# A change to a kernel

A Trainium2 kernel in raw Bass. Each change is traced through the code before it is run; then its result is given, and at the end why.

## The inputs

From the reference program:

~~~python
kernel_name = 'mk_adj_preln_d2_adj_r2_14fe14'
_drawn_inputs = setup_inputs
def setup_inputs(seed: int=0):
    np.random.seed(seed)
    _w = jnp.asarray
    def _rec_inputs():
        import jax
        import jax.numpy as jnp
        _gk = jax.random.key(seed)
        x = 7.22e-05 + 1 * jax.random.normal(jax.random.fold_in(_gk, 1), (8, 2048, 128), jnp.float32)
        _a = jax.random.bernoulli(jax.random.fold_in(_gk, 2), 0.0078125, (2048, 2048))
        _a = jnp.logical_or(_a, jnp.swapaxes(_a, -1, -2))
        _a = jnp.logical_or(_a, jnp.eye(2048, dtype=bool))
        _af = _a.astype(jnp.float32)
        _af = _af * jax.random.uniform(jax.random.fold_in(_gk, 3), (2048, 2048), jnp.float32, 0.05, 0.119748)
        adj = _af
        return (x, adj)
    x, adj = _rec_inputs()
    def _L0_gnn_setup():
        import jax, jax.numpy as jnp
        import numpy as np
        B, N, F_IN, F_OUT = (8, 2048, 128, 128)
        key = jax.random.key(seed)
        k1, k2, k3 = jax.random.split(key, 3)
        H = jax.random.normal(k1, (B, N, F_IN), dtype=jnp.float32)
        W = jax.random.normal(k2, (F_IN, F_OUT), dtype=jnp.float32) * (1.0 / np.sqrt(F_IN))
        A = jax.random.normal(k3, (N, N), dtype=jnp.float32) * (1.414 * np.sqrt(2.0 / (N + N)))
        return {'H': H, 'W': W, 'A': A}
    _L0_gnn_all = _L0_gnn_setup()
    _L0_gnn_in = {k: v for k, v in _L0_gnn_all.items() if k in ('W',)}
    del _L0_gnn_all
    def _L1_gnn_setup():
        import jax, jax.numpy as jnp
        import numpy as np
        B, J, F_IN, F_OUT = (8192, 17, 128, 128)
        key = jax.random.key(seed)
        k1, k2, k3, k4 = jax.random.split(key, 4)
        gain = 1.414
        bound = gain * np.sqrt(6.0 / (F_IN + F_OUT))
        W = jax.random.uniform(k2, (3, F_IN, F_OUT), dtype=jnp.float32, minval=-bound, maxval=bound)
        stdv = 1.0 / np.sqrt(F_OUT)
        bias = jax.random.uniform(k4, (F_OUT,), dtype=jnp.float32, minval=-stdv, maxval=stdv)
        return {'x': jax.random.normal(k1, (B, J, F_IN), dtype=jnp.float32), 'W': W, 'adj': jax.random.uniform(k3, (J, J), dtype=jnp.float32), 'bias': bias}
    _L1_gnn_all = _L1_gnn_setup()
    _L1_gnn_in = {k: v for k, v in _L1_gnn_all.items() if k in ('W', 'bias')}
    del _L1_gnn_all
    return {'x': x, 'adj': adj, 'L0_gnn_W': _L0_gnn_in['W'], 'L1_gnn_W': _L1_gnn_in['W'], 'L1_gnn_bias': _L1_gnn_in['bias']}
def setup_inputs(seed=0):
    import zlib
    import numpy as np
    out = dict(_drawn_inputs(seed))
    spreads = {}
    factors = {}
    for name, (base, spread) in spreads.items():
        noise = np.random.default_rng([zlib.crc32(name.encode()), seed]).standard_normal(out[name].shape)
        drawn = base * np.exp(spread * noise) if base else spread * noise
        out[name] = jnp.asarray(drawn.astype(out[name].dtype))
    for name, factor in factors.items():
        out[name] = (out[name] * factor).astype(out[name].dtype)
    return out
~~~

## The kernel

This version passes the check below. Parts that the changes do not touch are left out, as marked.

~~~python
import numpy as np
from contextlib import ExitStack
import concourse.bass as bass
from concourse import mybir
F32 = mybir.dt.float32
F32R = mybir.dt.float32r
ALU = mybir.AluOpType
ACT = mybir.ActivationFunctionType
AX = mybir.AxisListType
P = 128
B, N, F = 8, 2048, 128
NB = N // P
HB = B // 2
W = HB * F
NQ = 4
Q = N // NQ
EPS = 1e-5
L1 = 2 * NB
LAST = 4 * NB
class Step:
    def __init__(self, i, c):
        self.i, self.c = i, c
    def of(self, mul, add):
        return mul * self.c + add if self.i is None else self.i * (2 * mul) + (mul * self.c + add)
    def pair(self, shift, mul):
        k = mul * ((self.c + shift) // 2)
        return k if self.i is None else self.i * mul + k
def wait(eng, sem, value):
    if isinstance(value, int) and value <= 0:
        return
    eng.wait_ge(sem, value)
# ... lines 32 to 36 left out
    def single(*steps):
        for c in steps:
            body(Step(None, c))
# ... lines 40 to 48 left out
def build(nc, x, adj, w_l0, w_l1, bias, out):
    s_dram = nc.dram_tensor("s_dram", (NB, P, N), F32, kind="Internal").ap()
    at_dram = nc.dram_tensor("at_dram", (NB, P, N + P), F32, kind="Internal").ap()
    t_dram = nc.dram_tensor("t_dram", (L1, P, W), F32, kind="Internal").ap()
    g_dram = nc.dram_tensor("g_dram", (L1, P, 2 * W), F32, kind="Internal").ap()
    xv = x.rearrange("(h b) (n p) f -> h n p b f", b=HB, p=P)
    ov = out.rearrange("(h b) (n p) f -> h n p b f", b=HB, p=P)
    rows_v = adj.rearrange("(n p) m -> n p m", p=P)
    cols_v = adj.rearrange("(j p) (n c) -> n p j c", p=P, c=P)
    ctx = ExitStack()
    with ctx:
        def sb(name, shape, dt=F32, at=ctx):
            return at.enter_context(nc.sbuf_tensor(name, shape, dt))
        def sems(*names):
            return [ctx.enter_context(nc.semaphore(n)) for n in names]
        def many(name, n):
            return [ctx.enter_context(nc.semaphore(f"{name}{k}")) for k in range(n)]
        class Norm:
            def __init__(self, n, at=ctx):
                self.st, self.mv = sb(n + "_st", [P, HB, 6], at=at), sb(n + "_mv", [P, HB, 2], at=at)
                self.ve, self.rs, self.nm = (sb(n + k, [P, HB], at=at) for k in ("_ve", "_rs", "_nm"))
        with ExitStack() as sums:
            colacc = sb("colacc", [P, (NB - 1) * P], at=sums)
        Xh = sb("Xh", [P, NB, W], F32R)
        with ExitStack() as early:
            hst = sb("hst", [P, NB, W], at=early)
            rowb = sb("rowb", [P, 3, N], at=early)
            colb = sb("colb", [P, 3, N], at=early)
            sring = sb("sring", [P, 4, 4 * P], at=early)
            drow = sb("drow", [P, NB, NQ], at=early)
            n0s = [Norm("n0", early), Norm("n1", early)]
        Xl = sb("Xl", [P, NB, W], F32R)
# ... lines 81 to 84 left out
        C = sb("C", [P, NQ, Q])
        with ExitStack() as layer0:
            R = sb("R", [P, NQ, Q], at=layer0)
# ... lines 88 to 92 left out
        AT = sb("AT", [P, 2, N + P])
# ... lines 94 to 103 left out
        ident = sb("ident", [P, P])
        dmid = sb("dmid", [P, P])
        scal = sb("scal", [P, 4, NB])
# ... lines 107 to 109 left out
        mhalf, half = sb("mhalf", [P, NB]), sb("half", [P, NB])
        d1, d2 = sb("d1", [P, NB]), sb("d2", [P, NB])
        dsafe = sb("dsafe", [P, NB])
        ne, npn = Norm("ne"), Norm("np")
        psAcc = ctx.enter_context(nc.psum_tensor("psAcc", [P, 2, W], F32))
        psA = ctx.enter_context(nc.psum_tensor("psA", [P, 2, 4 * P], F32))
        psZ = ctx.enter_context(nc.psum_tensor("psZ", [P, W], F32))
        psW = ctx.enter_context(nc.psum_tensor("psW", [P, W], F32))
        psG = ctx.enter_context(nc.psum_tensor("psG", [P, 2, 512], F32))
        psD = psW[:, 0:NB]
        ld_row, ld_col = many("ld_row", 3), many("ld_col", 3)
        ld_x0 = many("ld_x0_", NB)
        ld_c, ld_r, st_s = many("ld_c", NQ), many("ld_r", NQ), many("st_s", NQ)
        st_at, st_t, ld_t, st_o = many("st_at", 2), many("st_t", 2), many("ld_t", 2), many("st_o", 2)
        ld_w, ld_diag, ld_bias, ld_xe, ld_xp, st_g, ld_g2, ld_lx = sems(
            "ld_w", "ld_diag", "ld_bias", "ld_xe", "ld_xp", "st_g", "ld_g2", "ld_lx")
        const0, ident_ok, whi_ok, wlo_ok, d_zero = sems("const0", "ident_ok", "whi_ok", "wlo_ok", "d_zero")
        p0T, p0S, p0R, p0C, p0D = sems("p0T", "p0S", "p0R", "p0C", "p0D")
        s0_st, s0_mv, s0_ve, s0_rs, s0_nm, s0_h = sems("s0_st", "s0_mv", "s0_ve", "s0_rs", "s0_nm", "s0_h")
        d_sums, d_sum, d_none, d_safe, d_inv, d_sq, d_ok = sems(
            "d_sums", "d_sum", "d_none", "d_safe", "d_inv", "d_sq", "d_ok")
        rT, S_ok, at_ok, lhi, llo, used = sems("rT", "S_ok", "at_ok", "lhi", "llo", "used")
        mk_c, mk_s, mk_ok = sems("mk_c", "mk_s", "mk_ok")
        prep_hi, prep_lo, gpre_lo = sems("prep_hi", "prep_lo", "gpre_lo")
        t0, t0hi, t0lo, w0_ok, hw0 = sems("t0", "t0hi", "t0lo", "w0_ok", "hw0")
# ... lines 135 to 139 left out
        p_st, p_mv, p_ve, p_rs, p_nm, p_h = sems("p_st", "p_mv", "p_ve", "p_rs", "p_nm", "p_h")
        lxh_ok, lxl_ok, g2h_ok, g2l_ok, slot_hi, slot_lo, acc1, o_ok = sems(
            "lxh_ok", "lxl_ok", "g2h_ok", "g2l_ok", "slot_hi", "slot_lo", "acc1", "o_ok")
        CH0 = [(k, g) for k in range(NB) for g in range(k // 4 + 1)]
        BELOW0 = [max(0, min(4, k - 4 * g)) for k, g in CH0]
        ADDS0 = [0]
        for w in BELOW0:
            ADDS0.append(ADDS0[-1] + (1 if w else 0))
        FIRST0 = [CH0.index((k, 0)) for k in range(NB)] + [len(CH0)]
        def stages(k):
            return (0, 1) if k == 0 else (k + 1,) if k < NB // 2 else (k + 1, k + 2) if k == NB // 2 else (k + 2,)
        def half_of(c):
            return (Xh, Xl) if (c // NB) % 2 == 0 else (Yh, Yl)
        T0 = [(yTh, yTl), (hTh, hTl)]
        def blocks(ap):
            return ap.rearrange("p (b f) -> p b f", f=F)
        def strip(dram, s, back, q=None):
            a = dram[bass.ds(s.of(1, -back), 1)].rearrange("o p m -> (o p) m")
            return a if q is None else a[:, q * Q:(q + 1) * Q]
        def step_wait(eng, sem, value):
            eng.wait_ge(const0, 1)
            wait(eng, sem, value)
        block = ctx.enter_context(nc.Block())
        @block.sync
        def _(sp):
            x1w = x1[:, 0, :]
            sp.dma_start(x1w[:, 0:F], w_l0).then_inc(ld_w, 16)
            sp.dma_start(x1w[:, F:4 * F].rearrange("p (k o) -> p k o", k=3),
                         w_l1.rearrange("k f o -> f k o")).then_inc(ld_w, 16)
            def load0(k):
                for m in stages(k):
                    if m < NB:
                        sp.dma_start(blocks(hst[:, m, :]), xv[0, m]).then_inc(ld_x0[m], 16)
                if k >= 3:
                    sp.wait_ge(p0S, FIRST0[k - 2])
                sp.dma_start(rowb[:, k % 3, 0:(k + 1) * P], rows_v[k, :, 0:(k + 1) * P]).then_inc(ld_row[k % 3], 16)
                if k:
                    sp.dma_start(colb[:, k % 3, 0:k * P].rearrange("p (j c) -> p j c", c=P),
                                 cols_v[k, :, 0:k, :]).then_inc(ld_col[k % 3], 16)
            def load_next(s, q):
                if s.c < NB:
                    step_wait(sp, rT, s.of(4, q - 3))
                    sp.dma_start(R[:, q, :], rows_v[bass.ds(s.of(1, 0), 1)].rearrange("o p m -> (o p) m")
                                 [:, q * Q:(q + 1) * Q]).then_inc(ld_r[q], 16)
                step_wait(sp, llo, s.of(4, q - 3))
                if 1 <= s.c <= NB:
                    step_wait(sp, st_s[q], s.of(16, 0))
                if s.c < NB:
                    src = cols_v[bass.ds(s.of(1, 0), 1), :, 4 * q:4 * q + 4, :].rearrange("o p j c -> (o p) j c")
                    sp.dma_start(C[:, q, :].rearrange("p (j c) -> p j c", c=P), src).then_inc(ld_c[q], 16)
                elif s.c < L1:
                    if s.c == NB:
                        sp.wait_ge(st_s[q], 16 * NB)
                    sp.dma_start(C[:, q, :], strip(s_dram, s, NB, q)).then_inc(ld_c[q], 16)
                else:
                    if s.c == L1:
                        for p in range(2):
                            sp.wait_ge(st_at[p], 16 * NB // 2)
                    back = L1 if s.c < L1 + NB else L1 + NB
                    sp.dma_start(C[:, q, :], strip(at_dram, s, back, q)).then_inc(ld_c[q], 16)
            for k in range(NB):
                load0(k)
            for q in range(NQ):
                load_next(Step(None, 0), q)
            sp.dma_start(scal[:, 3, :], bass.AP(adj.tensor, 0, [[N + 1, P], [(N + 1) * P, NB]]),
                         allow_slow_non_contiguous=True).then_inc(ld_diag, 16)
            sp.dma_start(biasb[:, :], bias.partition_broadcast(P)).then_inc(ld_bias, 16)
            sp.dma_start(blocks(xp[:, :]), xv[1, 0]).then_inc(ld_xp, 16)
            for q in range(NQ - 1):
# ... lines 209 to 265 left out
            def load_lx(s):
                back = L1 if s.c < L1 + NB else L1 + NB
                sp.dma_start(lx[:, :], strip(at_dram, s, back)[:, N:N + P]).then_inc(ld_lx, 16)
# ... lines 269 to 289 left out
        def _(pe):
            mm = nc.tensor.matmul
            pe.wait_ge(ident_ok, 2)
            pe.wait_ge(const0, 3)
            pe.wait_ge(d_zero, 2)
            def column_sums():
                pe.wait_ge(p0C, ADDS0[-1] + 1)
                for j in range(NB - 1):
                    last = mm(psD[:, j:j + 1], colacc[:, j * P:(j + 1) * P], ones[:, :], start=True, stop=True)
                last.then_inc(p0D, 1)
            def by_W0(dst, hi, lo):
                for b in range(HB):
                    f = slice(b * F, (b + 1) * F)
                    mm(dst[:, f], hi[:, f], Wh[:, 0:F], start=True, stop=False)
                    mm(dst[:, f], hi[:, f], Wl[:, 0:F], start=False, stop=False)
                    last = mm(dst[:, f], lo[:, f], Wh[:, 0:F], start=False, stop=True)
                return last
            def turn0(m):
                pe.wait_ge(s0_h, m + 1)
                wait(pe, t0hi, m - 1)
                wait(pe, t0lo, m - 1)
                for b in range(HB):
                    f = slice(b * F, (b + 1) * F)
                    last = nc.tensor.transpose(psAcc[:, m % 2, f], hst[:, m, f], ident[:, :])
                last.then_inc(t0, 1)
            def times_W0(m):
                if m == 0:
                    pe.wait_ge(wlo_ok, 1)
                pe.wait_ge(t0hi, m + 1)
                pe.wait_ge(t0lo, m + 1)
                wait(pe, hw0, m - 1)
                hi, lo = T0[m % 2]
                by_W0(psG[:, m % 2, :], hi, lo).then_inc(w0_ok, 1)
            def rows_T(s, q):
                wait(pe, ld_r[q], s.of(16, 16))
                wait(pe, at_ok, s.of(4, q - 1))
                for j in range(4):
                    last = nc.tensor.transpose(psA[:, q % 2, j * P:(j + 1) * P], R[:, q, j * P:(j + 1) * P], ident[:, :])
                last.then_inc(rT, 1)
            for n, (k, g) in enumerate(CH0):
                if g == 0:
                    pe.wait_ge(ld_row[k % 3], 16 * (k // 3 + 1))
                    if k:
                        pe.wait_ge(ld_col[k % 3], 16 * (k // 3 + (1 if k % 3 else 0)))
                if n >= 2:
                    pe.wait_ge(p0S, n - 1)
                for j in range(4 * g, min(4 * g + 4, k + 1)):
                    src = rowb[:, k % 3, j * P:(j + 1) * P] if j == k else colb[:, k % 3, j * P:(j + 1) * P]
                    last = nc.tensor.transpose(psA[:, n % 2, (j - 4 * g) * P:(j - 4 * g + 1) * P], src, ident[:, :])
                last.then_inc(p0T, 1)
                if g == k // 4:
                    for m in stages(k):
                        if m >= 4:
                            times_W0(m - 4)
                        if m >= 2:
                            turn0(m - 2)
            for q in range(2):
                pe.wait_ge(p0S, len(CH0) - 1 + q)
                rows_T(Step(None, 0), q)
            times_W0(NB - 2)
            rows_T(Step(None, 0), 2)
            column_sums()
            rows_T(Step(None, 0), 3)
            times_W0(NB - 1)
            def turn(src, sem):
                for b in range(HB):
                    last = nc.tensor.transpose(psZ[:, b * F:(b + 1) * F], src[:, b * F:(b + 1) * F], ident[:, :])
                last.then_inc(sem, 1)
            def finish(t, k):
                c = t.c
                if k == 3 and 1 <= c <= NB:
                    if c == 1:
                        pe.wait_ge(d_ok, 1)
                    wait(pe, yThi, t.of(1, 0))
                    wait(pe, yTlo, t.of(1, 0))
                    wait(pe, prep_hi, t.of(1, NB - 1))
                    wait(pe, prep_lo, t.of(1, NB - 1))
                    by_W0(psW[:, :], yTh, yTl).then_inc(yw_ok, 1)
                if k == 7 and 2 <= c < L1 + 2:
                    wait(pe, h2_ok, t.of(1, -1))
                    if c <= NB:
                        wait(pe, yThi, t.of(1, 0))
                        wait(pe, yTlo, t.of(1, 0))
                    wait(pe, hThi, t.of(1, -2))
                    wait(pe, hTlo, t.of(1, -2))
                    turn(h2, hT)
                if k == 11 and c < NB:
                    wait(pe, p_h, t.of(1, 1))
                    if c >= 2:
                        wait(pe, hThi, t.of(1, -1))
                        wait(pe, hTlo, t.of(1, -1))
                    else:
                        wait(pe, yThi, t.of(1, 0))
                        wait(pe, yTlo, t.of(1, 0))
                    turn(xp, yT)
                if k in (11, 14) and 2 <= c < L1 + 2:
                    if k == 11:
                        wait(pe, hThi, t.of(1, -1))
                        wait(pe, hTlo, t.of(1, -1))
                    for b in ((0, 1) if k == 11 else (2, 3)):
                        f = slice(b * F, (b + 1) * F)
                        wait(pe, gev, t.of(4, -8 + b - 1))
                        mm(psG[:, b % 2, 0:3 * F], hTh[:, f], Wh[:, F:4 * F], start=True, stop=False)
                        mm(psG[:, b % 2, 0:3 * F], hTh[:, f], Wl[:, F:4 * F], start=False, stop=False)
                        mm(psG[:, b % 2, 0:3 * F], hTl[:, f], Wh[:, F:4 * F], start=False, stop=True).then_inc(g_ok, 1)
            def body(t):
# ... lines 396 to 407 left out
                for q in range(NQ):
                    wait(pe, lhi, t.of(4, q + 1))
                    wait(pe, llo, t.of(4, q + 1))
                    for j in range(4):
                        k = 4 * q + j
                        lh, ll = Lh[:, q, j * P:(j + 1) * P], Ll[:, q, j * P:(j + 1) * P]
                        if c % NB == 0:
                            pe.wait_ge(prep_hi, c + k + 1)
                            if c < L1:
                                pe.wait_ge(prep_lo, c + k + 1)
                            else:
                                pe.wait_ge(gpre_lo, c - L1 + k + 1)
                        mm(acc, lh, rh[:, k, :], start=k == 0, stop=False)
                        mm(acc, lh, rl[:, k, :], start=False, stop=False)
                        mm(acc, ll, rh[:, k, :], start=False, stop=c < L1 and k == NB - 1).then_inc(used, 1)
                        finish(t, k)
                    if c < NB - 1:
                        rows_T(Step(t.i, c + 1), q)
# ... lines 426 to 435 left out
        def _(act):
            A = nc.scalar.activation
            act.wait_ge(ld_w, 32)
            A(Wh[:, :], x1[:, 0, :], ACT.Copy).then_inc(whi_ok, 1)
            act.wait_ge(const0, 3)
            def h0(n):
                act.wait_ge(s0_nm, n + 1)
                n0 = n0s[n % 2]
                for b in range(HB):
                    f = slice(b * F, (b + 1) * F)
                    last = A(hst[:, n, f], hst[:, n, f], ACT.Relu, bias=n0.nm[:, b:b + 1], scale=n0.rs[:, b:b + 1])
                last.then_inc(s0_h, 1)
            def turned0(m):
                act.wait_ge(t0, m + 1)
                wait(act, w0_ok, m - 1)
                A(T0[m % 2][0][:, :], psAcc[:, m % 2, :], ACT.Copy).then_inc(t0hi, 1)
            def got_W0(m):
                act.wait_ge(w0_ok, m + 1)
                A(hst[:, m, :], psG[:, m % 2, :], ACT.Copy).then_inc(hw0, 1)
            def copy_T(s, q):
                wait(act, rT, s.of(4, q + 1))
                if q == 0:
                    wait(act, st_at[s.c % 2], s.pair(0, 16))
                A(AT[:, s.c % 2, q * Q:(q + 1) * Q], psA[:, q % 2, :], ACT.Copy).then_inc(at_ok, 1)
            def split_hi(s, q):
                if s.c < NB:
                    wait(act, S_ok, s.of(4, q + 1))
                else:
                    wait(act, ld_c[q], s.of(16, 16))
                if s.c:
                    wait(act, used, s.of(16, -16 + 4 * q + 4))
                A(Lh[:, q, :], C[:, q, :], ACT.Relu if s.c < L1 else ACT.Copy).then_inc(lhi, 1)
                if s.c < NB:
                    act.dma_start(strip(s_dram, s, 0, q), C[:, q, :]).then_inc(st_s[q], 16)
            for n, (k, g) in enumerate(CH0):
                w = min(4, k + 1 - 4 * g) * P
                act.wait_ge(p0S, n + 1)
                A(sring[:, n % 4, 0:w], sring[:, n % 4, 0:w], ACT.Relu, accum_out=drow[:, k, g:g + 1]).then_inc(p0R, 1)
                if g == k // 4:
                    for m in stages(k):
                        if 1 <= m <= NB:
                            h0(m - 1)
                        if m >= 2:
                            turned0(m - 2)
                        if m >= 4:
                            got_W0(m - 4)
            copy_T(Step(None, 0), 0)
            copy_T(Step(None, 0), 1)
            split_hi(Step(None, 0), 0)
            copy_T(Step(None, 0), 2)
            got_W0(NB - 2)
            copy_T(Step(None, 0), 3)
            got_W0(NB - 1)
            for q in range(1, NQ):
                split_hi(Step(None, 0), q)
            for n in range(NB):
                act.wait_ge(d_inv, n // 4 + 1)
                act.wait_ge(hw0, n + 1)
                A(Xh[:, n, :], hst[:, n, :], ACT.Copy, scale=scal[:, 0, n:n + 1]).then_inc(prep_hi, 1)
            def gev_out(t, b):
                wait(act, tev, t.of(4, -8 + b + 1))
                if b == 0:
                    wait(act, st_g, t.of(16, -32))
                A(g12[:, :, b * F:(b + 1) * F],
                  psG[:, b % 2, F:3 * F].rearrange("p (k f) -> p k f", k=2), ACT.Copy).then_inc(gev, 1)
            def body(t):
                c = t.c
# ... lines 503 to 586 left out
        def _(dve):
            V = nc.vector
            def stats(nrm, src, st, mv, ve, seen):
                for b in range(HB):
                    last = V.bn_stats(nrm.st[:, b, :], src[:, b * F:(b + 1) * F])
                last.then_inc(st, 1)
                step_wait(dve, st, seen)
                for b in range(HB):
                    last = V.bn_aggr(nrm.mv[:, b, :], nrm.st[:, b, :])
                last.then_inc(mv, 1)
                wait(dve, mv, seen)
                V.tensor_scalar(nrm.ve[:, :], nrm.mv[:, :, 1], EPS, None, ALU.add).then_inc(ve, 1)
            def neg_mean(nrm, sem):
                V.scalar_tensor_tensor(out=nrm.nm[:, :], in0=nrm.mv[:, :, 0], scalar=-1.0, in1=nrm.rs[:, :],
                                       op0=ALU.mult, op1=ALU.mult).then_inc(sem, 1)
            def sum_T(s, q):
                wait(dve, at_ok, s.of(4, q + 1))
                wait(dve, ld_c[q], s.of(16, 16))
                V.tensor_tensor(C[:, q, :], AT[:, s.c % 2, q * Q:(q + 1) * Q], C[:, q, :], ALU.add).then_inc(S_ok, 1)
            def split_lo(s, q):
                wait(dve, lhi, s.of(4, q + 1))
                if s.c < L1:
                    V.scalar_tensor_tensor(out=Ll[:, q, :], in0=C[:, q, :], scalar=0.0, in1=Lh[:, q, :].bitcast(F32),
                                           op0=ALU.max, op1=ALU.subtract).then_inc(llo, 1)
                else:
                    V.tensor_tensor(Ll[:, q, :], C[:, q, :], Lh[:, q, :].bitcast(F32), ALU.subtract).then_inc(llo, 1)
# ... lines 613 to 615 left out
            dve.wait_ge(whi_ok, 1)
            V.tensor_tensor(Wl[:, :], x1[:, 0, :], Wh[:, :].bitcast(F32), ALU.subtract).then_inc(wlo_ok, 1)
            dve.wait_ge(d_zero, 2)
            def mean0(n):
                dve.wait_ge(s0_rs, n + 1)
                neg_mean(n0s[n % 2], s0_nm)
            def low0(m):
                dve.wait_ge(t0hi, m + 1)
                wait(dve, w0_ok, m - 1)
                hi, lo = T0[m % 2]
                V.tensor_tensor(lo[:, :], psAcc[:, m % 2, :], hi[:, :].bitcast(F32), ALU.subtract).then_inc(t0lo, 1)
            for n, (k, g) in enumerate(CH0):
                w = min(4, k + 1 - 4 * g) * P
                dve.wait_ge(p0T, n + 1)
                if n >= 4:
                    dve.wait_ge(p0R, n - 3)
                    wait(dve, p0C, ADDS0[n - 3] + 1)
                V.tensor_tensor(sring[:, n % 4, 0:w], psA[:, n % 2, 0:w], rowb[:, k % 3, 4 * g * P:4 * g * P + w],
                                ALU.add).then_inc(p0S, 1)
                if g == k // 4:
                    for m in stages(k):
                        if 1 <= m <= NB:
                            mean0(m - 1)
                        if m < NB:
                            wait(dve, s0_h, m - 1)
                            dve.wait_ge(ld_x0[m], 16)
                            stats(n0s[m % 2], hst[:, m, :], s0_st, s0_mv, s0_ve, m + 1)
                        if m >= 3:
                            low0(m - 3)
            low0(NB - 1)
            sum_T(Step(None, 0), 0)
            dve.wait_ge(p0R, len(CH0))
            V.reduce_sum(d2[:, :], drow[:, :, :], axis=AX.X).then_inc(d_sums, 1)
            dve.wait_ge(d_sums, 1)
            dve.wait_ge(p0D, 1)
            V.tensor_tensor(d1[:, :], psD[:, :], d2[:, :], ALU.add).then_inc(d_sum, 1)
            dve.wait_ge(d_sum, 1)
            V.tensor_scalar(d2[:, :], d1[:, :], 0.0, None, ALU.is_le).then_inc(d_none, 1)
            dve.wait_ge(d_none, 1)
            V.scalar_tensor_tensor(out=dsafe[:, :], in0=d1[:, :], scalar=0.5, in1=d2[:, :],
                                   op0=ALU.mult, op1=ALU.add).then_inc(d_safe, 1)
            for q in range(1, NQ):
                sum_T(Step(None, 0), q)
                split_lo(Step(None, 0), q - 1)
            split_lo(Step(None, 0), NQ - 1)
            for n in range(NB):
                dve.wait_ge(prep_hi, n + 1)
                V.scalar_tensor_tensor(out=Xl[:, n, :], in0=hst[:, n, :], scalar=scal[:, 0, n:n + 1],
                                       in1=Xh[:, n, :].bitcast(F32), op0=ALU.mult, op1=ALU.subtract).then_inc(prep_lo, 1)
            dve.wait_ge(d_inv, NQ)
            V.scalar_tensor_tensor(out=scal[:, 1, :], in0=scal[:, 0, :], scalar=-0.5, in1=scal[:, 0, :],
                                   op0=ALU.mult, op1=ALU.mult).then_inc(d_ok, 1)
            V.tensor_tensor(scal[:, 2, :], dsafe[:, :], scal[:, 0, :], ALU.mult).then_inc(d_sq, 1)
            dve.wait_ge(ld_diag, 16)
            dve.wait_ge(d_sq, 1)
# ... lines 671 to 772 left out
        def _(pool):
            G = nc.gpsimd
# ... lines 775 to 778 left out
            G.affine_select(out=ident[:, :], in_=ident[:, :], compare_op=ALU.not_equal, fill=1.0,
                            base=0, pattern=[[-1, P]], channel_multiplier=1).then_inc(ident_ok, 1)
            pool.wait_ge(const0, 3)
            G.memset(colacc[:, :], 0.0).then_inc(p0C, 1)
            def power(out, base, exponent):
                return G.tensor_tensor(out=out, in0=base, in1=exponent, op=ALU.pow)
            added = {}
            for n, (k, g) in enumerate(CH0):
                if BELOW0[n]:
                    w = BELOW0[n] * P
                    pool.wait_ge(p0R, n + 1)
                    pool.wait_ge(p0C, added.get(g, 1))
                    G.tensor_tensor(out=colacc[:, 4 * g * P:4 * g * P + w], in0=colacc[:, 4 * g * P:4 * g * P + w],
                                    in1=sring[:, n % 4, 0:w], op=ALU.add).then_inc(p0C, 1)
                    added[g] = ADDS0[n + 1] + 1
                if g == k // 4:
                    for m in stages(k):
                        if m < NB:
                            pool.wait_ge(s0_ve, m + 1)
                            power(n0s[m % 2].rs[:, :], n0s[m % 2].ve[:, :], mhalf[:, 0:HB]).then_inc(s0_rs, 1)
            pool.wait_ge(d_safe, 1)
            for i in range(0, NB, 4):
                power(scal[:, 0, i:i + 4], dsafe[:, i:i + 4], mhalf[:, 0:4]).then_inc(d_inv, 1)
            def masks(s):
                p = s.c % 2
                wait(pool, S_ok, s.of(4, 4))
                at = AT[:, p, :].rearrange("p (j c) -> p j c", c=P)
                if not isinstance(s.of(1, 0), int) or s.c:
                    step_wait(pool, mk_ok, s.of(1, 0))
                G.tensor_copy(dmid[:, :].rearrange("p (o c) -> p o c", o=1), at[:, bass.ds(s.of(1, 0), 1), :]).then_inc(mk_c, 1)
                wait(pool, mk_c, s.of(1, 1))
                G.tensor_tensor(out=tiny[:, :], in0=half[:, 0:1], in1=half[:, 0:1], op=ALU.add)
                G.affine_select(out=AT[:, p, N:N + P], in_=dmid[:, :], compare_op=ALU.is_gt, fill=0.0,
                                base=0, pattern=[[1, P]], channel_multiplier=-1)
                G.affine_select(out=dmid[:, :], in_=dmid[:, :], compare_op=ALU.is_gt, fill=0.0,
                                base=0, pattern=[[-1, P]], channel_multiplier=1).then_inc(mk_s, 1)
                step_wait(pool, mk_s, s.of(1, 1))
                G.tensor_copy(at[:, bass.ds(s.of(1, 0), 1), :], dmid[:, :].rearrange("p (o c) -> p o c", o=1)).then_inc(mk_ok, 1)
# ... lines 817 to 861 left out
_INS = ["x", "adj", "L0_gnn_W", "L1_gnn_W", "L1_gnn_bias"]
def kernel(**inputs):
# ... lines 864 to 869 left out
    for name in _INS:
        a = _np.ascontiguousarray(inputs[name])
        arrays[f"in_{name}"] = a
        args.append(nc.dram_tensor(f"in_{name}", a.shape, _mybir.dt.from_np(a.dtype), kind="ExternalInput").ap())
    args.append(nc.dram_tensor("result", (B, N, F), _mybir.dt.float32, kind="ExternalOutput").ap())
# ... lines 875 to 878 left out
~~~

## The check

Each version is built for the chip and then run in the instruction-level simulator with its race detector on. The run must end, and the outputs must be finite and agree with the reference within bounds. A version can fail by a data race, a semaphore race, a deadlock, NaN or inf, wrong values, a read of memory that it has not written, or a refusal by the build. The simulator fills memory that was never written with NaN and refuses most reads of bytes that still belong to an earlier tile.

## Change 1, to the kernel above

~~~diff
--- before.py
+++ after.py
@@ -125,7 +125,7 @@
             "ld_w", "ld_diag", "ld_bias", "ld_xe", "ld_xp", "st_g", "ld_g2", "ld_lx")
         const0, ident_ok, whi_ok, wlo_ok, d_zero = sems("const0", "ident_ok", "whi_ok", "wlo_ok", "d_zero")
         p0T, p0S, p0R, p0C, p0D = sems("p0T", "p0S", "p0R", "p0C", "p0D")
-        s0_st, s0_mv, s0_ve, s0_rs, s0_nm, s0_h = sems("s0_st", "s0_mv", "s0_ve", "s0_rs", "s0_nm", "s0_h")
+        s0_st, s0_mv, s0_ve, s0_rs, s0_nm, s0_h, s0_hp = sems("s0_st", "s0_mv", "s0_ve", "s0_rs", "s0_nm", "s0_h", "s0_hp")
         d_sums, d_sum, d_none, d_safe, d_inv, d_sq, d_ok = sems(
             "d_sums", "d_sum", "d_none", "d_safe", "d_inv", "d_sq", "d_ok")
         rT, S_ok, at_ok, lhi, llo, used = sems("rT", "S_ok", "at_ok", "lhi", "llo", "used")
@@ -140,14 +140,20 @@
         p_st, p_mv, p_ve, p_rs, p_nm, p_h = sems("p_st", "p_mv", "p_ve", "p_rs", "p_nm", "p_h")
         lxh_ok, lxl_ok, g2h_ok, g2l_ok, slot_hi, slot_lo, acc1, o_ok = sems(
             "lxh_ok", "lxl_ok", "g2h_ok", "g2l_ok", "slot_hi", "slot_lo", "acc1", "o_ok")
-        CH0 = [(k, g) for k in range(NB) for g in range(k // 4 + 1)]
+        CH0 = [(k, g) for k in reversed(range(NB)) for g in range(k // 4 + 1)]
         BELOW0 = [max(0, min(4, k - 4 * g)) for k, g in CH0]
         ADDS0 = [0]
         for w in BELOW0:
             ADDS0.append(ADDS0[-1] + (1 if w else 0))
-        FIRST0 = [CH0.index((k, 0)) for k in range(NB)] + [len(CH0)]
-        def stages(k):
-            return (0, 1) if k == 0 else (k + 1,) if k < NB // 2 else (k + 1, k + 2) if k == NB // 2 else (k + 2,)
+        FIRST0 = [CH0.index((NB - 1 - i, 0)) for i in range(NB)] + [len(CH0)]
+        STAGES = [(0,), (1, 2), (3,), (4, 5), (6,), (7, 8), (9, 10), (11, 12), (13, 14), (15, 16), (17,), (18,), (19,),
+                  (), (), ()]
+        def part(s, q):
+            return NQ - 1 - q if s.c == 0 else q
+        def degrees_done(e):
+            return FIRST0[4 * e + 4]
+        def batch(e):
+            return 4 * (NQ - 1 - e)
         def half_of(c):
             return (Xh, Xl) if (c // NB) % 2 == 0 else (Yh, Yl)
         T0 = [(yTh, yTl), (hTh, hTl)]
@@ -166,26 +172,29 @@
             sp.dma_start(x1w[:, 0:F], w_l0).then_inc(ld_w, 16)
             sp.dma_start(x1w[:, F:4 * F].rearrange("p (k o) -> p k o", k=3),
                          w_l1.rearrange("k f o -> f k o")).then_inc(ld_w, 16)
-            def load0(k):
-                for m in stages(k):
-                    if m < NB:
+            def load0(i):
+                k = NB - 1 - i
+                for j in STAGES[i]:
+                    if j < NB:
+                        m = NB - 1 - j
                         sp.dma_start(blocks(hst[:, m, :]), xv[0, m]).then_inc(ld_x0[m], 16)
-                if k >= 3:
-                    sp.wait_ge(p0S, FIRST0[k - 2])
-                sp.dma_start(rowb[:, k % 3, 0:(k + 1) * P], rows_v[k, :, 0:(k + 1) * P]).then_inc(ld_row[k % 3], 16)
+                if i >= 3:
+                    sp.wait_ge(p0S, FIRST0[i - 2])
+                sp.dma_start(rowb[:, i % 3, 0:(k + 1) * P], rows_v[k, :, 0:(k + 1) * P]).then_inc(ld_row[i % 3], 16)
                 if k:
-                    sp.dma_start(colb[:, k % 3, 0:k * P].rearrange("p (j c) -> p j c", c=P),
-                                 cols_v[k, :, 0:k, :]).then_inc(ld_col[k % 3], 16)
+                    sp.dma_start(colb[:, i % 3, 0:k * P].rearrange("p (j c) -> p j c", c=P),
+                                 cols_v[k, :, 0:k, :]).then_inc(ld_col[i % 3], 16)
             def load_next(s, q):
                 if s.c < NB:
                     step_wait(sp, rT, s.of(4, q - 3))
                     sp.dma_start(R[:, q, :], rows_v[bass.ds(s.of(1, 0), 1)].rearrange("o p m -> (o p) m")
-                                 [:, q * Q:(q + 1) * Q]).then_inc(ld_r[q], 16)
+                                 [:, part(s, q) * Q:(part(s, q) + 1) * Q]).then_inc(ld_r[q], 16)
                 step_wait(sp, llo, s.of(4, q - 3))
                 if 1 <= s.c <= NB:
                     step_wait(sp, st_s[q], s.of(16, 0))
                 if s.c < NB:
-                    src = cols_v[bass.ds(s.of(1, 0), 1), :, 4 * q:4 * q + 4, :].rearrange("o p j c -> (o p) j c")
+                    j = 4 * part(s, q)
+                    src = cols_v[bass.ds(s.of(1, 0), 1), :, j:j + 4, :].rearrange("o p j c -> (o p) j c")
                     sp.dma_start(C[:, q, :].rearrange("p (j c) -> p j c", c=P), src).then_inc(ld_c[q], 16)
                 elif s.c < L1:
                     if s.c == NB:
@@ -197,9 +206,11 @@
                             sp.wait_ge(st_at[p], 16 * NB // 2)
                     back = L1 if s.c < L1 + NB else L1 + NB
                     sp.dma_start(C[:, q, :], strip(at_dram, s, back, q)).then_inc(ld_c[q], 16)
-            for k in range(NB):
-                load0(k)
-            for q in range(NQ):
+            for i in range(NB):
+                load0(i)
+                if i == NB - 4:
+                    load_next(Step(None, 0), 0)
+            for q in range(1, NQ):
                 load_next(Step(None, 0), q)
             sp.dma_start(scal[:, 3, :], bass.AP(adj.tensor, 0, [[N + 1, P], [(N + 1) * P, NB]]),
                          allow_slow_non_contiguous=True).then_inc(ld_diag, 16)
@@ -292,9 +303,10 @@
             pe.wait_ge(ident_ok, 2)
             pe.wait_ge(const0, 3)
             pe.wait_ge(d_zero, 2)
-            def column_sums():
-                pe.wait_ge(p0C, ADDS0[-1] + 1)
-                for j in range(NB - 1):
+            def column_sums(e):
+                pe.wait_ge(p0C, ADDS0[degrees_done(e)] + 1)
+                wait(pe, d_sum, e)
+                for j in range(batch(e), min(batch(e) + 4, NB - 1)):
                     last = mm(psD[:, j:j + 1], colacc[:, j * P:(j + 1) * P], ones[:, :], start=True, stop=True)
                 last.then_inc(p0D, 1)
             def by_W0(dst, hi, lo):
@@ -304,13 +316,14 @@
                     mm(dst[:, f], hi[:, f], Wl[:, 0:F], start=False, stop=False)
                     last = mm(dst[:, f], lo[:, f], Wh[:, 0:F], start=False, stop=True)
                 return last
-            def turn0(m):
-                pe.wait_ge(s0_h, m + 1)
-                wait(pe, t0hi, m - 1)
-                wait(pe, t0lo, m - 1)
+            def turn0(j):
+                pe.wait_ge(s0_h, j + 1)
+                pe.wait_ge(s0_hp, j + 1)
+                wait(pe, t0hi, j - 1)
+                wait(pe, t0lo, j - 1)
                 for b in range(HB):
                     f = slice(b * F, (b + 1) * F)
-                    last = nc.tensor.transpose(psAcc[:, m % 2, f], hst[:, m, f], ident[:, :])
+                    last = nc.tensor.transpose(psAcc[:, j % 2, f], hst[:, NB - 1 - j, f], ident[:, :])
                 last.then_inc(t0, 1)
             def times_W0(m):
                 if m == 0:
@@ -327,30 +340,31 @@
                     last = nc.tensor.transpose(psA[:, q % 2, j * P:(j + 1) * P], R[:, q, j * P:(j + 1) * P], ident[:, :])
                 last.then_inc(rT, 1)
             for n, (k, g) in enumerate(CH0):
+                i = NB - 1 - k
                 if g == 0:
-                    pe.wait_ge(ld_row[k % 3], 16 * (k // 3 + 1))
+                    pe.wait_ge(ld_row[i % 3], 16 * (i // 3 + 1))
                     if k:
-                        pe.wait_ge(ld_col[k % 3], 16 * (k // 3 + (1 if k % 3 else 0)))
+                        pe.wait_ge(ld_col[i % 3], 16 * (i // 3 + 1))
                 if n >= 2:
                     pe.wait_ge(p0S, n - 1)
                 for j in range(4 * g, min(4 * g + 4, k + 1)):
-                    src = rowb[:, k % 3, j * P:(j + 1) * P] if j == k else colb[:, k % 3, j * P:(j + 1) * P]
+                    src = rowb[:, i % 3, j * P:(j + 1) * P] if j == k else colb[:, i % 3, j * P:(j + 1) * P]
                     last = nc.tensor.transpose(psA[:, n % 2, (j - 4 * g) * P:(j - 4 * g + 1) * P], src, ident[:, :])
                 last.then_inc(p0T, 1)
                 if g == k // 4:
-                    for m in stages(k):
-                        if m >= 4:
-                            times_W0(m - 4)
-                        if m >= 2:
-                            turn0(m - 2)
+                    for j in STAGES[i]:
+                        if j >= 4:
+                            times_W0(j - 4)
+                        if 2 <= j < NB + 2:
+                            turn0(j - 2)
+                    if i in (4, 8, 12):
+                        column_sums(i // 4 - 1)
             for q in range(2):
                 pe.wait_ge(p0S, len(CH0) - 1 + q)
                 rows_T(Step(None, 0), q)
-            times_W0(NB - 2)
-            rows_T(Step(None, 0), 2)
-            column_sums()
-            rows_T(Step(None, 0), 3)
-            times_W0(NB - 1)
+            column_sums(NQ - 1)
+            for q in range(2, NQ):
+                rows_T(Step(None, 0), q)
             def turn(src, sem):
                 for b in range(HB):
                     last = nc.tensor.transpose(psZ[:, b * F:(b + 1) * F], src[:, b * F:(b + 1) * F], ident[:, :])
@@ -410,6 +424,7 @@
                     wait(pe, llo, t.of(4, q + 1))
                     for j in range(4):
                         k = 4 * q + j
+                        kd = 4 * part(t, q) + j
                         lh, ll = Lh[:, q, j * P:(j + 1) * P], Ll[:, q, j * P:(j + 1) * P]
                         if c % NB == 0:
                             pe.wait_ge(prep_hi, c + k + 1)
@@ -417,9 +432,9 @@
                                 pe.wait_ge(prep_lo, c + k + 1)
                             else:
                                 pe.wait_ge(gpre_lo, c - L1 + k + 1)
-                        mm(acc, lh, rh[:, k, :], start=k == 0, stop=False)
-                        mm(acc, lh, rl[:, k, :], start=False, stop=False)
-                        mm(acc, ll, rh[:, k, :], start=False, stop=c < L1 and k == NB - 1).then_inc(used, 1)
+                        mm(acc, lh, rh[:, kd, :], start=k == 0, stop=False)
+                        mm(acc, lh, rl[:, kd, :], start=False, stop=False)
+                        mm(acc, ll, rh[:, kd, :], start=False, stop=c < L1 and k == NB - 1).then_inc(used, 1)
                         finish(t, k)
                     if c < NB - 1:
                         rows_T(Step(t.i, c + 1), q)
@@ -438,25 +453,31 @@
             act.wait_ge(ld_w, 32)
             A(Wh[:, :], x1[:, 0, :], ACT.Copy).then_inc(whi_ok, 1)
             act.wait_ge(const0, 3)
-            def h0(n):
-                act.wait_ge(s0_nm, n + 1)
-                n0 = n0s[n % 2]
-                for b in range(HB):
+            def h0(j):
+                act.wait_ge(s0_nm, j + 1)
+                n0 = n0s[j % 2]
+                m = NB - 1 - j
+                for b in range(HB // 2):
                     f = slice(b * F, (b + 1) * F)
-                    last = A(hst[:, n, f], hst[:, n, f], ACT.Relu, bias=n0.nm[:, b:b + 1], scale=n0.rs[:, b:b + 1])
+                    last = A(hst[:, m, f], hst[:, m, f], ACT.Relu, bias=n0.nm[:, b:b + 1], scale=n0.rs[:, b:b + 1])
                 last.then_inc(s0_h, 1)
-            def turned0(m):
-                act.wait_ge(t0, m + 1)
-                wait(act, w0_ok, m - 1)
-                A(T0[m % 2][0][:, :], psAcc[:, m % 2, :], ACT.Copy).then_inc(t0hi, 1)
-            def got_W0(m):
-                act.wait_ge(w0_ok, m + 1)
-                A(hst[:, m, :], psG[:, m % 2, :], ACT.Copy).then_inc(hw0, 1)
+            def turned0(j):
+                act.wait_ge(t0, j + 1)
+                wait(act, w0_ok, j - 1)
+                A(T0[j % 2][0][:, :], psAcc[:, j % 2, :], ACT.Relu).then_inc(t0hi, 1)
+            def got_W0(j):
+                act.wait_ge(w0_ok, j + 1)
+                A(hst[:, NB - 1 - j, :], psG[:, j % 2, :], ACT.Copy).then_inc(hw0, 1)
+            def scaled_hi(e):
+                act.wait_ge(d_inv, e + 1)
+                act.wait_ge(hw0, 4 * e + 4)
+                for n in range(batch(e), batch(e) + 4):
+                    A(Xh[:, n, :], hst[:, n, :], ACT.Copy, scale=scal[:, 0, n:n + 1]).then_inc(prep_hi, 1)
             def copy_T(s, q):
                 wait(act, rT, s.of(4, q + 1))
                 if q == 0:
                     wait(act, st_at[s.c % 2], s.pair(0, 16))
-                A(AT[:, s.c % 2, q * Q:(q + 1) * Q], psA[:, q % 2, :], ACT.Copy).then_inc(at_ok, 1)
+                A(AT[:, s.c % 2, part(s, q) * Q:(part(s, q) + 1) * Q], psA[:, q % 2, :], ACT.Copy).then_inc(at_ok, 1)
             def split_hi(s, q):
                 if s.c < NB:
                     wait(act, S_ok, s.of(4, q + 1))
@@ -466,32 +487,29 @@
                     wait(act, used, s.of(16, -16 + 4 * q + 4))
                 A(Lh[:, q, :], C[:, q, :], ACT.Relu if s.c < L1 else ACT.Copy).then_inc(lhi, 1)
                 if s.c < NB:
-                    act.dma_start(strip(s_dram, s, 0, q), C[:, q, :]).then_inc(st_s[q], 16)
+                    act.dma_start(strip(s_dram, s, 0, part(s, q)), C[:, q, :]).then_inc(st_s[q], 16)
             for n, (k, g) in enumerate(CH0):
                 w = min(4, k + 1 - 4 * g) * P
                 act.wait_ge(p0S, n + 1)
                 A(sring[:, n % 4, 0:w], sring[:, n % 4, 0:w], ACT.Relu, accum_out=drow[:, k, g:g + 1]).then_inc(p0R, 1)
                 if g == k // 4:
-                    for m in stages(k):
-                        if 1 <= m <= NB:
-                            h0(m - 1)
-                        if m >= 2:
-                            turned0(m - 2)
-                        if m >= 4:
-                            got_W0(m - 4)
+                    i = NB - 1 - k
+                    for j in STAGES[i]:
+                        if 1 <= j <= NB:
+                            h0(j - 1)
+                        if 2 <= j < NB + 2:
+                            turned0(j - 2)
+                        if j >= 4:
+                            got_W0(j - 4)
+                    if i in (6, 10, 14):
+                        scaled_hi(i // 4 - 1)
             copy_T(Step(None, 0), 0)
             copy_T(Step(None, 0), 1)
-            split_hi(Step(None, 0), 0)
-            copy_T(Step(None, 0), 2)
-            got_W0(NB - 2)
-            copy_T(Step(None, 0), 3)
-            got_W0(NB - 1)
-            for q in range(1, NQ):
+            for q in range(NQ):
                 split_hi(Step(None, 0), q)
-            for n in range(NB):
-                act.wait_ge(d_inv, n // 4 + 1)
-                act.wait_ge(hw0, n + 1)
-                A(Xh[:, n, :], hst[:, n, :], ACT.Copy, scale=scal[:, 0, n:n + 1]).then_inc(prep_hi, 1)
+                if q < 2:
+                    copy_T(Step(None, 0), q + 2)
+            scaled_hi(NQ - 1)
             def gev_out(t, b):
                 wait(act, tev, t.of(4, -8 + b + 1))
                 if b == 0:
@@ -602,7 +620,7 @@
             def sum_T(s, q):
                 wait(dve, at_ok, s.of(4, q + 1))
                 wait(dve, ld_c[q], s.of(16, 16))
-                V.tensor_tensor(C[:, q, :], AT[:, s.c % 2, q * Q:(q + 1) * Q], C[:, q, :], ALU.add).then_inc(S_ok, 1)
+                V.tensor_tensor(C[:, q, :], AT[:, s.c % 2, part(s, q) * Q:(part(s, q) + 1) * Q], C[:, q, :], ALU.add).then_inc(S_ok, 1)
             def split_lo(s, q):
                 wait(dve, lhi, s.of(4, q + 1))
                 if s.c < L1:
@@ -619,49 +637,61 @@
             def mean0(n):
                 dve.wait_ge(s0_rs, n + 1)
                 neg_mean(n0s[n % 2], s0_nm)
-            def low0(m):
-                dve.wait_ge(t0hi, m + 1)
-                wait(dve, w0_ok, m - 1)
-                hi, lo = T0[m % 2]
-                V.tensor_tensor(lo[:, :], psAcc[:, m % 2, :], hi[:, :].bitcast(F32), ALU.subtract).then_inc(t0lo, 1)
+            def low0(j):
+                dve.wait_ge(t0hi, j + 1)
+                wait(dve, w0_ok, j - 1)
+                hi, lo = T0[j % 2]
+                V.scalar_tensor_tensor(out=lo[:, :], in0=psAcc[:, j % 2, :], scalar=0.0, in1=hi[:, :].bitcast(F32),
+                                       op0=ALU.max, op1=ALU.subtract).then_inc(t0lo, 1)
+            def degrees(e):
+                o = slice(batch(e), batch(e) + 4)
+                dve.wait_ge(p0R, degrees_done(e))
+                V.reduce_sum(d2[:, o], drow[:, o, :], axis=AX.X).then_inc(d_sums, 1)
+                dve.wait_ge(d_sums, e + 1)
+                dve.wait_ge(p0D, e + 1)
+                V.tensor_tensor(d1[:, o], psD[:, o], d2[:, o], ALU.add).then_inc(d_sum, 1)
+                dve.wait_ge(d_sum, e + 1)
+                V.tensor_scalar(d2[:, o], d1[:, o], 0.0, None, ALU.is_le).then_inc(d_none, 1)
+                dve.wait_ge(d_none, e + 1)
+                V.scalar_tensor_tensor(out=dsafe[:, o], in0=d1[:, o], scalar=0.5, in1=d2[:, o],
+                                       op0=ALU.mult, op1=ALU.add).then_inc(d_safe, 1)
+            def scaled_lo(e):
+                for i in range(4):
+                    n = batch(e) + i
+                    dve.wait_ge(prep_hi, 4 * e + i + 1)
+                    V.scalar_tensor_tensor(out=Xl[:, n, :], in0=hst[:, n, :], scalar=scal[:, 0, n:n + 1],
+                                           in1=Xh[:, n, :].bitcast(F32), op0=ALU.mult, op1=ALU.subtract).then_inc(prep_lo, 1)
             for n, (k, g) in enumerate(CH0):
                 w = min(4, k + 1 - 4 * g) * P
                 dve.wait_ge(p0T, n + 1)
                 if n >= 4:
                     dve.wait_ge(p0R, n - 3)
                     wait(dve, p0C, ADDS0[n - 3] + 1)
-                V.tensor_tensor(sring[:, n % 4, 0:w], psA[:, n % 2, 0:w], rowb[:, k % 3, 4 * g * P:4 * g * P + w],
+                i = NB - 1 - k
+                V.tensor_tensor(sring[:, n % 4, 0:w], psA[:, n % 2, 0:w], rowb[:, i % 3, 4 * g * P:4 * g * P + w],
                                 ALU.add).then_inc(p0S, 1)
                 if g == k // 4:
-                    for m in stages(k):
-                        if 1 <= m <= NB:
-                            mean0(m - 1)
-                        if m < NB:
-                            wait(dve, s0_h, m - 1)
-                            dve.wait_ge(ld_x0[m], 16)
-                            stats(n0s[m % 2], hst[:, m, :], s0_st, s0_mv, s0_ve, m + 1)
-                        if m >= 3:
-                            low0(m - 3)
-            low0(NB - 1)
+                    if i in (4, 8, 12):
+                        degrees(i // 4 - 1)
+                    for j in STAGES[i]:
+                        if 1 <= j <= NB:
+                            mean0(j - 1)
+                        if j < NB:
+                            wait(dve, s0_h, j - 1)
+                            wait(dve, s0_hp, j - 1)
+                            dve.wait_ge(ld_x0[NB - 1 - j], 16)
+                            stats(n0s[j % 2], hst[:, NB - 1 - j, :], s0_st, s0_mv, s0_ve, j + 1)
+                        if 3 <= j < NB + 3:
+                            low0(j - 3)
+                    if i in (6, 10, 14):
+                        scaled_lo(i // 4 - 1)
             sum_T(Step(None, 0), 0)
-            dve.wait_ge(p0R, len(CH0))
-            V.reduce_sum(d2[:, :], drow[:, :, :], axis=AX.X).then_inc(d_sums, 1)
-            dve.wait_ge(d_sums, 1)
-            dve.wait_ge(p0D, 1)
-            V.tensor_tensor(d1[:, :], psD[:, :], d2[:, :], ALU.add).then_inc(d_sum, 1)
-            dve.wait_ge(d_sum, 1)
-            V.tensor_scalar(d2[:, :], d1[:, :], 0.0, None, ALU.is_le).then_inc(d_none, 1)
-            dve.wait_ge(d_none, 1)
-            V.scalar_tensor_tensor(out=dsafe[:, :], in0=d1[:, :], scalar=0.5, in1=d2[:, :],
-                                   op0=ALU.mult, op1=ALU.add).then_inc(d_safe, 1)
-            for q in range(1, NQ):
-                sum_T(Step(None, 0), q)
-                split_lo(Step(None, 0), q - 1)
-            split_lo(Step(None, 0), NQ - 1)
-            for n in range(NB):
-                dve.wait_ge(prep_hi, n + 1)
-                V.scalar_tensor_tensor(out=Xl[:, n, :], in0=hst[:, n, :], scalar=scal[:, 0, n:n + 1],
-                                       in1=Xh[:, n, :].bitcast(F32), op0=ALU.mult, op1=ALU.subtract).then_inc(prep_lo, 1)
+            degrees(NQ - 1)
+            for q in range(NQ):
+                split_lo(Step(None, 0), q)
+                if q < NQ - 1:
+                    sum_T(Step(None, 0), q + 1)
+            scaled_lo(NQ - 1)
             dve.wait_ge(d_inv, NQ)
             V.scalar_tensor_tensor(out=scal[:, 1, :], in0=scal[:, 0, :], scalar=-0.5, in1=scal[:, 0, :],
                                    op0=ALU.mult, op1=ALU.mult).then_inc(d_ok, 1)
@@ -782,6 +812,10 @@
             G.memset(colacc[:, :], 0.0).then_inc(p0C, 1)
             def power(out, base, exponent):
                 return G.tensor_tensor(out=out, in0=base, in1=exponent, op=ALU.pow)
+            def root(e):
+                o = slice(batch(e), batch(e) + 4)
+                pool.wait_ge(d_safe, e + 1)
+                power(scal[:, 0, o], dsafe[:, o], mhalf[:, 0:4]).then_inc(d_inv, 1)
             added = {}
             for n, (k, g) in enumerate(CH0):
                 if BELOW0[n]:
@@ -792,13 +826,21 @@
                                     in1=sring[:, n % 4, 0:w], op=ALU.add).then_inc(p0C, 1)
                     added[g] = ADDS0[n + 1] + 1
                 if g == k // 4:
-                    for m in stages(k):
-                        if m < NB:
-                            pool.wait_ge(s0_ve, m + 1)
-                            power(n0s[m % 2].rs[:, :], n0s[m % 2].ve[:, :], mhalf[:, 0:HB]).then_inc(s0_rs, 1)
-            pool.wait_ge(d_safe, 1)
-            for i in range(0, NB, 4):
-                power(scal[:, 0, i:i + 4], dsafe[:, i:i + 4], mhalf[:, 0:4]).then_inc(d_inv, 1)
+                    i = NB - 1 - k
+                    if i in (5, 9, 13):
+                        root(i // 4 - 1)
+                    for j in STAGES[i]:
+                        if j < NB:
+                            n0, m = n0s[j % 2], NB - 1 - j
+                            pool.wait_ge(s0_ve, j + 1)
+                            power(n0.rs[:, :], n0.ve[:, :], mhalf[:, 0:HB]).then_inc(s0_rs, 1)
+                            pool.wait_ge(s0_rs, j + 1)
+                            for b in range(HB // 2, HB):
+                                f = slice(b * F, (b + 1) * F)
+                                last = G.tensor_scalar(hst[:, m, f], hst[:, m, f], n0.mv[:, b, 0:1], n0.rs[:, b:b + 1],
+                                                       ALU.subtract, ALU.mult)
+                            last.then_inc(s0_hp, 1)
+            root(NQ - 1)
             def masks(s):
                 p = s.c % 2
                 wait(pool, S_ok, s.of(4, 4))
~~~

### Trace

1. The diff, in order.
 - Semaphores: `s0_hp` is added.
 - Tables: `CH0` runs k from 15 to 0; `FIRST0` is indexed by i = 15-k; `STAGES` replaces `stages(k)`; `part`, `degrees_done` and `batch` are new.
 - SP: `load0(i)` uses ring slots i % 3 of `rowb`/`colb`. `load_next(Step(None, 0), 0)` moves to after i = 12. Step 0 loads its quarters of `R` and `C` through `part`.
 - PE: `column_sums(e)` is split in four (`psD`, `p0D`). `turn0` also waits `s0_hp`. The chunk loop uses `STAGES[i]`, then `column_sums` at i = 4, 8, 12. Step 0 matmuls read `rh`/`rl` at `kd`.
 - ACT: `h0` does two blocks of `hst`, `turned0` uses Relu, and `scaled_hi(e)` and `part` appear in the copies and stores.
 - DVE: `low0` takes max with 0; `degrees(e)` runs at i = 4, 8, 12; `scaled_lo(e)` runs at i = 6, 10, 14.
 - Pool: `root(e)` at i = 5, 9, 13, and a `tensor_scalar` on two blocks of `hst` that increments `s0_hp`.

2. Tables. Chunks per k are 4 for 15..12, 3 for 11..8, 2 for 7..4, 1 for 3..0. So `FIRST0` is 0, 4, 8, 12, 16, 19, 22, 25, 28, 30, 32, 34, 36, 37, 38, 39, 40. `degrees_done` gives 16, 28, 36, 40 for e = 0..3, and `batch` gives 12, 8, 4, 0. Is a degree complete that early? Column block j gets its adds from rows k > j, and its row sum from row k = j. Blocks 12..15 see only k = 12..15, which are chunks 0..15. `ADDS0[16]` is 15, since (12,3) has nothing below the diagonal, and the memset supplies the extra 1 on `p0C`. The arithmetic is sound.

3. Ring slots on SP and PE. At i = 3, SP waits `p0S` for `FIRST0[1]` = 4, the chunks of i = 0, before refilling slot 0. At i = 15 it waits for `FIRST0[13]` = 37, which covers i = 12. Both `ld_row` and `ld_col` now want 16*(i//3+1); i = 0 loads a column strip as well, since k = 15, so slot 0 counts 16, 32 and so on. At i = 15, k = 0 and only the row is awaited. No hole here.

4. The early quarter load. `load_next(Step(None, 0), 0)` writes `R[:, 0, :]` and `C[:, 0, :]`; its `rT` and `llo` waits are at -3 and vanish. Can these bytes lie over `rowb` or `colb`? The allocations between `Xl` and `C` are left out. The earlier code issued the same loads after `load0(15)`, with slots for i = 13, 14, 15 possibly still live, and all three slots were in use there; the move therefore exposes no ring slot not already exposed. The missing sizes prevent an independent byte sum.

5. The shared overlays. `Xh` starts where `colacc` stood; 15*128*4 = 7680 bytes cover `Xh` blocks 0..3. `scaled_hi(3)` is the first to write those, after `d_inv` 4, which follows `d_safe` 4, `p0D` 4 and the last read of `colacc`. `Xl` starts where `hst` stood, 2048 bytes a block on both sides, and `scaled_lo` reads and writes the same block. That is ordered.

6. Norm buffers and the Pool half. Pool's `tensor_scalar` reads `n0.mv` and `n0.rs` after `pool.wait_ge(s0_rs, j + 1)`. DVE rewrites that slot at stage j+2 after `wait(dve, s0_hp, j + 1)` in that stage's terms, meaning stage j is finished. `hst` blocks 0,1 belong to ACT and 2,3 to Pool, which are disjoint. Pool writes no relu; `turned0` uses Relu and `low0` uses max, so the values agree. Operands are fp32 SBUF, within what Pool may touch.

7. PSUM banks. `column_sums(e)` writes `psW` after `d_sum` reaches e, so the DVE read of batch e-1 is over. `degrees(e)` reads after `p0D` e+1. The Trainium skill's PSUM page asks for a guard by bank and quadrant rather than by address, and these two waits are exactly such a guard. They also tie PE and DVE to each other in both directions, so the program order on both queues needs a walk.

8. Order inside one i. PE: chunks, every stage j in `STAGES[i]`, then `column_sums(i // 4 - 1)`. DVE: chunks, `degrees(i // 4 - 1)`, then the stages. So at i = 4, 8, 12, DVE performs no stage until PE has finished all of its stages. Do PE's stages need any DVE stage of the same i?

9. General needs of PE stage j: `times_W0(j-4)` waits `t0lo` j-3, which is `low0(j-4)`, in DVE stage j-1. `turn0(j-2)` waits `s0_h` j-1, which is ACT's `h0(j-2)` in stage j-1, which needs `s0_nm` j-1 from DVE stage j-1. So PE stage j always needs DVE stage j-1.

10. i = 4, `STAGES[4]` = (6,). PE stage 6 needs DVE stage 5, which is in `STAGES[3]` = (4, 5). DVE did it before the chunks of i = 4. `column_sums(0)` then runs, `p0D` becomes 1, and `degrees(0)` goes on. It closes.

11. i = 8, `STAGES[8]` = (13, 14). DVE chunks 28, 29 finish, then `degrees(1)` reaches `dve.wait_ge(p0D, e + 1)`, that is `p0D` >= 2. The value is 1, left by `column_sums(0)`. PE, after the same chunks, does stage 13: it needs DVE stage 12, in `STAGES[7]` = (11, 12), which is done. PE then enters stage 14: `times_W0(10)` waits `pe.wait_ge(t0lo, m + 1)`, that is `t0lo` >= 11. The eleventh increment is `low0(10)`, issued by DVE in stage 13, because `low0(j - 3)` with j = 13 gives 10. DVE stage 13 stands behind `degrees(1)`. The second `p0D` increment is `column_sums(1)`, which stands behind stage 14 on PE.

12. Can another line break this cycle? `p0D` is incremented only by `last.then_inc(p0D, 1)` in `column_sums`, and `t0lo` only in `low0` among the printed lines. DVE stages 0..12 give `low0(0)`..`low0(9)`, so `t0lo` stays at 10. Even past that wait, `turn0(12)` needs `s0_h` 13, hence `mean0(12)` from DVE stage 13, blocked the same way. No load or timing enters.

13. Remaining places. At i = 12 `STAGES[12]` = (19,) is single; PE needs `low0(15)` from stage 18 at i = 11, so that place would not block. `scaled_hi` at i = 6 waits `hw0` 4, and `got_W0(3)` comes in stage 7 at i = 5, so it is served. Pool's `root(1)` at i = 9 waits `d_safe` 2, which never arrives, as a consequence of the cycle. In the printed step 0 lines the quarter order is consistent: `part` reverses loads, AT copies, stores and the `kd` index alike. `body` is partly left out; the verdict does not use it.

14. Weighing. The overlay, ring, norm and PSUM accesses found above are ordered up to i = 8. The cycle between PE stage 14 and DVE `degrees(1)` is met on every schedule, ahead of any output. The forecast is a hang: PE waits on `t0lo` 11, DVE waits on `p0D` 2.

Verdict before the run: it deadlocks (chance of passing: 2 in 100).

### Result

The version deadlocked.

~~~text
DeadlockException: Deadlock detected!
simulate(): machine quiescent with 17 timeline(s) still parked — deadlock:
  core 0 I-104: parked on SemWait { wait: SyncWait { sync_type: semaphore, id: 156, ant_name: Some("p0S"), wait_mode: sem_ge_imm, wait_value: Some(32), wait_reg: None }, receive_overhead_ns: 0 }
  core 0 I-1924: parked on SemWait { wait: SyncWait { sync_type: semaphore, id: 188, ant_name: Some("t0lo"), wait_mode: sem_ge_imm, wait_value: Some(11), wait_reg: None }, receive_overhead_ns: 12 }
  core 0 I-4905: parked on SemWait { wait: SyncWait { sync_type: semaphore, id: 164, ant_name: Some("s0_nm"), wait_mode: sem_ge_imm, wait_value: Some(13), wait_reg: None }, receive_overhead_ns: 8 }
  core 0 I-6646: parked on SemWait { wait: SyncWait { sync_type: semaphore, id: 159, ant_name: Some("p0D"), wait_mode: sem_ge_imm, wait_value: Some(2), wait_reg: None }, receive_overhead_ns: 7 }
  core 0 I-8353: parked on SemWait { wait: SyncWait { sync_type: semaphore, id: 162, ant_name: Some("s0_ve"), wait_mode: sem_ge_imm, wait_value: Some(14), wait_reg: None }, receive_overhead_ns: 35 }
[cut]
~~~

## Trying a fix

Step 11 found it: `t0lo` 11 is PE in `times_W0(10)`, `p0D` 2 is DVE in `degrees(1)`; the rest of the cut list follows. Each i needs `column_sums` before PE's stages; moving it there keeps `degrees` early and covers i = 4, 12 alike.

~~~diff
--- before.py
+++ after.py
@@ -353,4 +353,6 @@
                 last.then_inc(p0T, 1)
                 if g == k // 4:
+                    if i in (4, 8, 12):
+                        column_sums(i // 4 - 1)
                     for j in STAGES[i]:
                         if j >= 4:
@@ -358,6 +360,4 @@
                         if 2 <= j < NB + 2:
                             turn0(j - 2)
-                    if i in (4, 8, 12):
-                        column_sums(i // 4 - 1)
             for q in range(2):
                 pe.wait_ge(p0S, len(CH0) - 1 + q)
~~~

At i = 8, `column_sums(1)` needs only `p0C` through chunk 27 and `d_sum` 1, both from work before i = 8. It raises `p0D` to 2, so DVE reaches stage 13 and `low0(10)`. Stages then depend only on stages of lower or equal j. Matmul order into `psD` and its guards stay. The remaining risk is a fault that the hang hid: the early quarter load or left-out body lines. Chance of passing: 85 in 100.

The patched version passed the check.

The run confirms the cure; the patched version was not run on a chip. "Each i needs `column_sums` before PE's stages" is too wide: only i = 8 does, and moving `degrees` behind DVE's stages would break that cycle too. PE's stages at i = 4, 8, 12 now wait for the column adds in `p0C`; at i = 4 and 12 the cycle did not require that. The change's early batches stay.

## Why change 1 failed

The rule comes from the code: each stream runs in order, and an increment behind a parked wait does not fire until that wait is met. Before the change DVE reached its one `p0D` wait after `low0(NB - 1)`, so no `t0lo` increment stood behind it. A chip would hang too, since the debugging page of the Trainium skill names an unsatisfiable set of semaphore waits as a cause of hangs (not run).

The trace in hindsight. The verdict was right. Steps 8 to 12 decided it: they set the two queue orders side by side and followed i = 8 to the two parked waits. The tables of step 2 and the single-stage checks at i = 4 and i = 12 recount correctly.

Step 4 rested on left-out allocations and on what the earlier code exposed, so its closure was weak. The patched version keeps that early load and passes, which settles it for the check only. The same pass covers the overlay, norm and `psW` accesses of steps 5 to 7. The trace named no second fault, and the patched version's run showed none.

To carry over. When a wait on one engine and its increment on another are placed in loops that already feed each other, compare their places relative to the other work on both queues, and walk every trip, since a one-stage trip can pass where a two-stage trip closes a cycle.
